# Reworked start-up and tail of the fused attention and expert kernel: earlier chunk and routing schedule, first-pair loads split over two DMA queues, PE warm-up bridge, and a six-bank score rotation after the last row maximum

A Trainium2 kernel in raw Bass, reviewed for correctness before it was run.

## The reference

~~~python
import numpy as np
import jax
import jax.numpy as jnp
def _softmax(x, axis=-1):
    return jax.nn.softmax(x, axis=axis)
def _gelu(x):
    return jax.nn.gelu(x, approximate=True)
def _silu(x):
    return jax.nn.silu(x)
def _sigmoid(x):
    return jax.nn.sigmoid(x)
def _layernorm(x, axis=-1, eps=1e-05):
    m = jnp.mean(x, axis=axis, keepdims=True)
    v = jnp.var(x, axis=axis, keepdims=True)
    return (x - m) / jnp.sqrt(v + eps)
def _scatter_add(tgt, idx, src, axis=0):
    return tgt.at[idx].add(src)
def _segment_sum(src, seg, n):
    return jax.ops.segment_sum(src, seg, n)
kernel_name = 'mk_prb_d1_jaxref_r8_9a3f7e'
def setup_inputs(seed: int=0):
    np.random.seed(seed)
    _w = jnp.asarray
    def _L0_attn_setup():
        import jax, jax.numpy as jnp
        import numpy as np
        B, S, E, H = (4, 256, 128, 16)
        D = E // H
        def _split_heads(x):
            b, s, _ = x.shape
            return x.reshape(b, s, H, D).transpose(0, 2, 1, 3)
        key = jax.random.key(seed)
        ks = jax.random.split(key, 6)
        scale = 1.0 / np.sqrt(E)
        return {'inputs': jax.random.normal(ks[0], (B, S, E), dtype=jnp.float32), 'Wq': jax.random.normal(ks[1], (E, E), dtype=jnp.float32) * scale, 'bq': jnp.zeros((E,), dtype=jnp.float32), 'Wk': jax.random.normal(ks[2], (E, E), dtype=jnp.float32) * scale, 'bk': jnp.zeros((E,), dtype=jnp.float32), 'Wv': jax.random.normal(ks[3], (E, E), dtype=jnp.float32) * scale, 'bv': jnp.zeros((E,), dtype=jnp.float32), 'Wo': jax.random.normal(ks[4], (E, E), dtype=jnp.float32) * scale, 'bo': jnp.zeros((E,), dtype=jnp.float32)}
    _L0_attn_in = _L0_attn_setup()
    def _L0_ffn_setup():
        import jax, jax.numpy as jnp
        import numpy as np
        TOP_K = 2
        key = jax.random.key(seed)
        k0, k1, k2, k3, k4 = jax.random.split(key, 5)
        B, S, D, H, E = (4, 256, 128, 256, 8)
        x = jax.random.normal(k0, (B, S, D), dtype=jnp.float32)
        router_w = jax.random.normal(k1, (E, D), dtype=jnp.float32) * D ** (-0.5)
        w_gate = jax.random.normal(k2, (E, D, H), dtype=jnp.float32) * D ** (-0.5)
        w_up = jax.random.normal(k3, (E, D, H), dtype=jnp.float32) * D ** (-0.5)
        w_down = jax.random.normal(k4, (E, H, D), dtype=jnp.float32) * H ** (-0.5)
        return {'x': x, 'router_w': router_w, 'w_gate': w_gate, 'w_up': w_up, 'w_down': w_down}
    _L0_ffn_in = _L0_ffn_setup()
    _d = {'L0_attn_inputs': _L0_attn_in['inputs'], 'L0_attn_Wq': _L0_attn_in['Wq'], 'L0_attn_bq': _L0_attn_in['bq'], 'L0_attn_Wk': _L0_attn_in['Wk'], 'L0_attn_bk': _L0_attn_in['bk'], 'L0_attn_Wv': _L0_attn_in['Wv'], 'L0_attn_bv': _L0_attn_in['bv'], 'L0_attn_Wo': _L0_attn_in['Wo'], 'L0_attn_bo': _L0_attn_in['bo'], 'L0_ffn_router_w': _L0_ffn_in['router_w'], 'L0_ffn_w_gate': _L0_ffn_in['w_gate'], 'L0_ffn_w_up': _L0_ffn_in['w_up'], 'L0_ffn_w_down': _L0_ffn_in['w_down']}
    _x0 = _d['L0_attn_inputs']
    _d['L0_attn_inputs'] = jax.random.normal(jax.random.fold_in(jax.random.key(seed), 1), (4, 1024, 128), dtype=_x0.dtype)
    del _x0
    return _d
def reference(L0_attn_inputs, L0_attn_Wq, L0_attn_bq, L0_attn_Wk, L0_attn_bk, L0_attn_Wv, L0_attn_bv, L0_attn_Wo, L0_attn_bo, L0_ffn_router_w, L0_ffn_w_gate, L0_ffn_w_up, L0_ffn_w_down):
    def _L0_attn_ref(inputs, Wq, bq, Wk, bk, Wv, bv, Wo, bo):
        import jax, jax.numpy as jnp
        import numpy as np
        B, S, E, H = (4, 256, 128, 16)
        D = E // H
        def _split_heads(x):
            b, s, _ = x.shape
            return x.reshape(b, s, H, D).transpose(0, 2, 1, 3)
        q = _split_heads(inputs @ Wq + bq)
        k = _split_heads(inputs @ Wk + bk)
        v = _split_heads(inputs @ Wv + bv)
        inv_sqrt_d = jnp.float32(1.0) / jnp.sqrt(jnp.float32(D))
        scores = jnp.einsum('bhqd,bhkd->bhqk', q, k) * inv_sqrt_d
        weights = jax.nn.softmax(scores, axis=-1)
        attn = jnp.einsum('bhqk,bhkd->bhqd', weights, v)
        attn = attn.transpose(0, 2, 1, 3).reshape(inputs.shape[0], -1, E)
        return attn @ Wo + bo
    def _L0_ffn_ref(x, router_w, w_gate, w_up, w_down):
        import jax, jax.numpy as jnp
        import numpy as np
        TOP_K = 2
        B, S, D = x.shape
        E = router_w.shape[0]
        xt = x.reshape(-1, D)
        logits = xt @ router_w.T
        topk_vals, topk_idx = jax.lax.top_k(logits, TOP_K)
        g = jax.nn.sigmoid(topk_vals)
        g = g / (g.sum(axis=-1, keepdims=True) + 1e-10)
        out = jnp.zeros_like(xt)
        for e in range(E):
            ge = jnp.sum(jnp.where(topk_idx == e, g, jnp.zeros_like(g)), axis=-1)
            h = jax.nn.silu(xt @ w_gate[e]) * (xt @ w_up[e])
            out = out + ge[:, None] * (h @ w_down[e])
        return out.reshape(B, S, D)
    x = L0_attn_inputs
    xn = _layernorm(x, axis=-1)
    x = x + _L0_attn_ref(xn, L0_attn_Wq, L0_attn_bq, L0_attn_Wk, L0_attn_bk, L0_attn_Wv, L0_attn_bv, L0_attn_Wo, L0_attn_bo) + _L0_ffn_ref(xn, L0_ffn_router_w, L0_ffn_w_gate, L0_ffn_w_up, L0_ffn_w_down)
    return x
_drawn_inputs = setup_inputs
def setup_inputs(seed=0):
    import zlib
    import numpy as np
    out = dict(_drawn_inputs(seed))
    spreads = {'L0_attn_bq': (0.0, 0.8),
     'L0_attn_bk': (0.0, 0.8),
     'L0_attn_bv': (0.0, 0.1),
     'L0_attn_bo': (0.0, 0.1)}
    factors = {}
    for name, (base, spread) in spreads.items():
        noise = np.random.default_rng([zlib.crc32(name.encode()), seed]).standard_normal(out[name].shape)
        drawn = base * np.exp(spread * noise) if base else spread * noise
        out[name] = jnp.asarray(drawn.astype(out[name].dtype))
    for name, factor in factors.items():
        out[name] = (out[name] * factor).astype(out[name].dtype)
    return out
~~~

## The kernel before

This version passed the check below.

Parts that the change does not touch are left out, as marked.

~~~python
from contextlib import ExitStack
import numpy as np
import concourse.bass as bass
from concourse import mybir
F32 = mybir.dt.float32
F32R = mybir.dt.float32r
I32 = mybir.dt.int32
U32 = mybir.dt.uint32
BF16 = mybir.dt.bfloat16
ALU = mybir.AluOpType
ACT = mybir.ActivationFunctionType
AX = mybir.AxisListType
P = 128
B, S, E = 4, 1024, 128
H = 16
D = E // H
NE = 8
F = 256
T = B * S
NT = T // P
CH = 512
NC = T // CH
TPC = CH // P
KT = S // P
NP = B * H // 2
PPB = H // 2
U = NP * KT
ROWS_M = 34
ROWS_S = 36
VC = D + 1
LX = 11
LV = 2
NPB = 4
NQ = 4
XW = E + 5
SCALE = float(np.float32(1.0) / np.sqrt(np.float32(D)))
EPS = 1e-5
BIG = 1.7e38
WARM = 24
TOP = -4096
TILES = 2 * NT + NE
FF0 = 44
LOADS = 16 * 8
STEPS = ((0, 0, 1, 0), (0, 1, 1, 1), (1, 0, 0, 0), (1, 1, 0, 1))
def cluster_unit(c):
    return FF0 + 11 * c // 4
CL_AT = {cluster_unit(c): c for c in range(TILES + 2)}
MT_AT = {KT * p + KT - LX: p for p in range(NP)}
EV_AT = {KT * p + KT - 1 + LV: p for p in range(NP)}
OT_AT = {KT * p + KT + LV: p for p in range(NP)}
AT_AT = {KT * (PPB * b + PPB) + LV + 2: b for b in range(B)}
YO_AT = {KT * (PPB * b + PPB) + LV + 3: b for b in range(B)}
UNITS = range(-LX, U + LV + 4)
REST = range(2, NC)
CHUNK_AT = {}
for _c in REST:
    for _job, _step in (("turn", 4 * (_c - 2)), ("lg", 4 * (_c - 2) + 2), ("q", 8 * (_c - 2) + 3), ("k", 8 * (_c - 2) + 5),
                        ("v", 8 * (_c - 2) + 7)):
        CHUNK_AT.setdefault((_step // 4 - LX, _step % 4), []).append((_job, _c))
UPPER_AT = {2 * (c - 2) + 1 - LX: c for c in REST}
LOGITS_AT = NC - 2 - LX
ROUTE_AT = {r - 4: r for r in range(12)}
SUM_AT = {U - 4 + b: b for b in range(B)}
RANKS_AT = 0
def numbers():
    s_no, x_no = {}, {}
    for job in (("turn", 0), ("turn", 1), ("q", 0), ("k", 0), ("v", 0), ("q", 1), ("k", 1), ("v", 1)):
        s_no[job] = len(s_no)
    for u in UNITS:
        for n, (mh, _, sh, q) in enumerate(STEPS):
            for job in CHUNK_AT.get((u, n), ()):
                if job[0] != "lg":
                    s_no[job] = len(s_no)
            if n == 2 and u in CL_AT:
                c = CL_AT[u]
                s_no["rows", c] = len(s_no)
                if 1 <= c <= TILES:
                    s_no["gu", c - 1] = len(s_no)
            if 0 <= u < U:
                s_no["score", u, sh, q] = len(s_no)
            if 0 <= u + LX < U and ("max", u + LX, mh) not in x_no:
                x_no["max", u + LX, mh] = len(x_no)
        if u in MT_AT:
            s_no["shift", MT_AT[u]] = len(s_no)
        if u in OT_AT:
            x_no["out", OT_AT[u]] = len(x_no)
        if u == RANKS_AT:
            x_no["ranks",] = len(x_no)
        for a in range(2):
            if u in AT_AT:
                s_no["at", AT_AT[u], a] = len(s_no)
            if u in YO_AT:
                s_no["yo", YO_AT[u], a] = len(s_no)
    return s_no, x_no
S_NO, X_NO = numbers()
def build(nc, x, Wq, bq, Wk, bk, Wv, bv, Wo, bo, router_w, w_gate, w_up, w_down, out):
    ctx = ExitStack()
    with ctx:
        ctx.enter_context(nc.allow_non_contiguous_dma(reason="bias columns"))
        def sb(name, shape, dt=F32):
            return ctx.enter_context(nc.sbuf_tensor(name, shape, dt))
        def sem(name):
            return ctx.enter_context(nc.semaphore(name))
        def sems(name, n=2):
            return [sem(f"{name}{k}") for k in range(n)]
        def dram(name, shape, dt):
            return nc.dram_tensor(name, shape, dt).ap()
# ... lines 108 to 151 left out
        rw_in = sb("rw_in", [NE, E])
        ident = sb("ident", [P, P])
        rank = sb("rank", [P, NE])
        before = sb("before", [P, P], BF16)
        ones = sb("ones", [P, P], BF16)
        ones_f = sb("ones_f", [P, NE * NT])
        steps_i = sb("steps_i", [P, TILES], I32)
        steps = sb("steps", [P, TILES])
        stats = sb("stats", [P, NT, 6])
        mom = sb("mom", [P, 6, NT])
        lg = sb("lg", [P, NT, NE])
        gm = sb("gm", [P, 8, 2, NT])
        chosen = sb("chosen", [P, NE, NT], BF16)
        counts = sb("counts", [P, 6, NE])
        tile_f = sb("tile_f", [P, TILES])
        tile_expert = sb("tile_expert", [P, TILES], I32)
        slot_f = sb("slot_f", [P, 2, NT])
        slot = sb("slot", [P, 2, NT], U32)
        ps = ctx.enter_context(nc.psum_tensor("ps", [P, 8, CH], F32))
        x_t = x.rearrange("b (m p) e -> p (b m) e", p=P)
        out_t = out.rearrange("b (m p) e -> p (b m) e", p=P)
        def s_bank(j):
            return j % 3
        def x_bank(i):
            return 3 + 2 * (i % 2)
        x_in, proj_in, small_in, wo_in = sems("x_in", B), sem("proj_in"), sem("small_in"), sem("wo_in")
        ident_step, const_step, before_step, steps_ready = (sem(n) for n in ("ident_step", "const_step", "before_step", "steps_ready"))
        zeros_ready, zeros_stored, pads_ready, pv_zero = (
            sem(n) for n in ("zeros_ready", "zeros_stored", "pads_ready", "pv_zero"))
        stat_done, mom_step, var_ready, std_ready, rstd_ready = (sem(n) for n in ("stat_done", "mom_step", "var_ready", "std_ready", "rstd_ready"))
        rw_T, rw_ready, bv_ready, bo_ps, bo_ready = (sem(n) for n in ("rw_T", "rw_ready", "bv_ready", "bo_ps", "bo_ready"))
        xn_ready, xn_rest, lg_ps, id_ready, acc_set, added = (sem(n) for n in ("xn_ready", "xn_rest", "lg_ps", "id_ready", "acc_set", "added"))
        lg_ready, hi_ready, lo_ready = (sem(n) for n in ("lg_ready", "hi_ready", "lo_ready"))
        parts_stored = sems("parts_stored", NC)
        chosen_ready, gexp_in, gexp_out, routed, rows_ready = (sem(n) for n in (
            "chosen_ready", "gexp_in", "gexp_out", "routed", "rows_ready"))
        scattered, acc_in, sum_step = sem("scattered"), sems("acc_in", B), sem("sum_step")
        qk_in, s_filled, s_read, x_filled, x_read = sems("qk_in", NQ), sem("s_filled"), sem("s_read"), sem("x_filled"), sem("x_read")
        pv_done, o_out, recip_ready = sem("pv_done"), sem("o_out"), sem("recip_ready")
        m_step, m_split, m_in = sem("m_step"), sem("m_split"), sems("m_in")
# ... lines 192 to 194 left out
        def s_full(*job):
            return S_NO[job] + 1
        def x_full(*job):
            return X_NO[job] + 1
        block = ctx.enter_context(nc.Block())
        @block.sync
        def _(sp):
            def load_x(b):
                n = NT // B
                sp.dma_start(x_sb[:, b * n:(b + 1) * n, 0:E], x_t[:, b * n:(b + 1) * n, :]).then_inc(x_in[b], 16)
            load_x(0)
            sp.dma_start(wq[:, :], Wq).then_inc(proj_in, 16)
            sp.dma_start(wk[:, :], Wk).then_inc(proj_in, 16)
            sp.dma_start(wv[:, :], Wv).then_inc(proj_in, 16)
            for b in range(1, B):
                load_x(b)
            def store_parts(c):
                s, t = c % 2, slice(c * CH, (c + 1) * CH)
                sp.wait_ge(hi_ready, 2 * c + 1)
                sp.dma_start(q_dram[:, 0, :, t], hi_st[:, s, 0, :]).then_inc(parts_stored[c], 16)
                sp.wait_ge(hi_ready, 2 * c + 2)
                for k in (0, 2):
                    sp.dma_start(k_dram[:, k, :, t], hi_st[:, s, 1, :]).then_inc(parts_stored[c], 16)
                sp.wait_ge(lo_ready, 2 * c + 1)
                sp.dma_start(q_dram[:, 1, :, t], lo_st[:, s, 0, :]).then_inc(parts_stored[c], 16)
                sp.wait_ge(lo_ready, 2 * c + 2)
                sp.dma_start(k_dram[:, 1, :, t], lo_st[:, s, 1, :]).then_inc(parts_stored[c], 16)
            def load_pair(p):
                s, b, h0 = p % NQ, p // PPB, 2 * (p % PPB)
                if p >= NQ:
                    sp.wait_ge(s_filled, s_full("score", KT * (p - NQ) + KT - 1, 0, 1))
                for c in range(2 * b, 2 * b + 2):
                    sp.wait_ge(parts_stored[c], 80)
                t = slice(b * S, (b + 1) * S)
                for h in range(2):
                    for a in range(2):
                        r = slice(64 * h + 16 * a, 64 * h + 16 * a + 16)
                        sp.dma_start(qk[s][r, 0, :].bitcast(F32),
                                     q_dram[h0 + h, :, :, t].rearrange("k d t -> (k d) t")).then_inc(qk_in[s], 16)
                        sp.dma_start(qk[s][r, 1, :].bitcast(F32),
                                     k_dram[h0 + h, a:a + 2, :, t].rearrange("k d t -> (k d) t")).then_inc(qk_in[s], 16)
            def shift_rows(p):
                sp.wait_ge(s_read, s_full("shift", p))
                for h in range(2):
                    sp.dma_start(qk[p % NQ][64 * h + 34:64 * h + 36, 0, :].bitcast(F32),
                                 m_rows[16 * h:16 * h + 16, p % 2, :]).then_inc(m_in[p % 2], 16)
            def expert_of(t):
                return nc.values_load(tile_expert[0:1, t:t + 1], engines=[mybir.EngineType.SP], min_val=0, max_val=NE - 1,
                                      skip_runtime_bounds_check_because="it counts how many of seven ends are passed")
            def load_gate_up(t):
# ... lines 245 to 304 left out
        def _(pool):
            pool.memset(ident[:, :], 0.0).then_inc(ident_step, 1)
            pool.wait_ge(ident_step, 1)
            pool.affine_select(out=ident[:, :], in_=ident[:, :], compare_op=ALU.not_equal, fill=1.0, base=0,
                               pattern=[[-1, P]], channel_multiplier=1).then_inc(ident_step, 1)
            pool.wait_ge(ident_step, 2)
            for s in range(NQ):
                for h in range(2):
                    for z in range(2):
                        pool.memset(qk[s][64 * h + 32:64 * h + 36, z, :].bitcast(F32), float(z)).then_inc(pads_ready, 1)
                        pool.wait_ge(pads_ready, 4 * s + 2 * h + z + 1)
            pool.iota(steps_i[:, :], [[1, TILES]], base=0, channel_multiplier=0).then_inc(steps_ready, 1)
# ... lines 317 to 327 left out
            def lower(c):
                s = c % 2
                pool.wait_ge(parts_stored[c - 2], 80)
                for z in range(2):
                    pool.wait_ge(hi_ready, 2 * c + z + 1)
                    pool.tensor_tensor(lo_st[:, s, z, :], qk_st[:, s, z, :], hi_st[:, s, z, :], ALU.subtract).then_inc(lo_ready, 1)
            pieces = slots_dram.rearrange("(a p c) e -> a p (c e)", p=P, c=8)
            pool.wait_ge(qk_in[0], LOADS)
            pool.wait_ge(zeros_ready, 1)
            for k in range(TILES // 8):
# ... lines 338 to 348 left out
            def gate_of(t):
                s = t % 4
                pool.wait_ge(xg_in[s], 16 * (t // 4 + 1))
                if t >= 4:
                    pool.wait_ge(s_read, s_full("rows", t - 2))
                pool.tensor_scalar(gate_is[:, 0, :], xg[:, s, E:E + 2], tile_f[:, t:t + 1], None, ALU.is_equal).then_inc(gate_step, 1)
                pool.wait_ge(gate_step, 3 * t + 1)
                pool.tensor_tensor(gate_is[:, 1, :], gate_is[:, 0, :], xg[:, s, E + 2:E + 4], ALU.mult).then_inc(gate_step, 1)
                pool.wait_ge(gate_step, 3 * t + 2)
                pool.tensor_scalar(ids[:, s:s + 1], xg[:, s, E + 4:E + 5], rows_f[:, 0:1], None, ALU.max).then_inc(gate_step, 1)
                pool.wait_ge(gate_step, 3 * t + 3)
                pool.tensor_tensor(gate[:, s:s + 1], gate_is[:, 1, 0:1], gate_is[:, 1, 1:2], ALU.add).then_inc(gate_ready, 1)
                pool.wait_ge(gate_ready, t + 1)
            def hidden(t):
                s = t % 2
                pool.wait_ge(s_read, s_full("gu", t))
                pool.tensor_tensor(gxu[:, :], gu[:, s, 0, :], gu[:, s, 1, :], ALU.mult).then_inc(hid_step, 1)
                pool.tensor_scalar(th[:, s, :], th[:, s, :], 1.0, 0.5, ALU.add, ALU.mult).then_inc(hid_step, 1)
# ... lines 367 to 371 left out
            def add_result(t):
                pool.wait_ge(s_read, s_full("rows", t + 2))
                if t == 0:
                    pool.wait_ge(acc_set, 32)
# ... lines 376 to 386 left out
        def _(act):
# ... lines 388 to 404 left out
            def take_turn(c):
                j = S_NO["turn", c]
                act.wait_ge(s_filled, j + 1)
                act.activation(xnT[:, c, :], ps[:, s_bank(j), :], ACT.Copy).then_inc(s_read, 1)
            def take_q(c):
                j = S_NO["q", c]
                if c >= 2:
                    act.wait_ge(lo_ready, 2 * c - 2)
                act.wait_ge(s_filled, j + 1)
                act.activation(qk_st[:, c % 2, 0, :], ps[:, s_bank(j), :], ACT.Identity, bias=bcol[:, 3:4], scale=SCALE).then_inc(s_read, 1)
            def take_k(c):
                j = S_NO["k", c]
                act.wait_ge(s_filled, j + 1)
                act.activation(qk_st[:, c % 2, 1, :], ps[:, s_bank(j), :], ACT.Identity, bias=bcol[:, 1:2]).then_inc(s_read, 1)
            def take_v(c):
                j = S_NO["v", c]
                act.wait_ge(s_filled, j + 1)
                act.activation(v_all[:, c * TPC:(c + 1) * TPC, :, 0:D],
                               ps[:, s_bank(j), :].rearrange("p (n h d) -> p n h d", h=H, d=D), ACT.Copy).then_inc(s_read, 1)
            def take_chunk_job(job, c):
                if job == "turn":
                    take_turn(c)
                    if c + 1 < NC:
                        norm(c + 1)
                if job == "q":
                    take_q(c)
                if job == "k":
                    take_k(c)
                if job == "v":
                    take_v(c)
            root(0)
            act.wait_ge(rw_T, 1)
            act.activation(rw_cols[:, :], ps[:, 7, 0:NE], ACT.Copy).then_inc(rw_ready, 1)
            act.wait_ge(const_step, NE + 2)
            take_turn(0)
            take_turn(1)
            take_q(0)
            take_k(0)
            take_v(0)
            take_q(1)
            take_k(1)
            take_v(1)
            root(1)
            norm(2)
            def gate_exp():
                act.wait_ge(gexp_in, 1)
                act.activation(gm[:, 2], gm[:, 1], ACT.Exp).then_inc(gexp_out, 1)
            def weights(u, h, q):
                if u >= NPB:
                    act.wait_ge(pv_done, u - NPB + 1)
                j = S_NO["score", u, h, q]
                act.wait_ge(s_filled, j + 1)
                act.activation(probs[:, u % NPB, q, h, :], ps[:, s_bank(j), :], ACT.Exp).then_inc(s_read, 1)
            def take_out(p):
                act.wait_ge(pv_done, KT * p + KT)
                if p >= 2:
                    act.wait_ge(x_filled, x_full("out", p - 2))
                act.activation(o_sb[:, p % 2, :], ps[:, 7, :], ACT.Copy).then_inc(o_out, 1)
            def take_shift(p):
                j = S_NO["shift", p]
                act.wait_ge(s_filled, j + 1)
                if p >= 2:
                    act.wait_ge(m_in[p % 2], 32 * (p // 2))
                act.activation(m_rows[:, p % 2, :], ps[0:32, s_bank(j), 0:P], ACT.Copy).then_inc(s_read, 1)
            def take_rows(c):
                j = S_NO["rows", c]
                act.wait_ge(s_filled, j + 1)
                if c < TILES:
# ... lines 473 to 475 left out
                if c >= 2:
# ... lines 477 to 480 left out
                    ins = act.activation(result[:, t % 3, :], ps[:, s_bank(j), P:P + E], ACT.Copy, scale=gate[:, t % 4:t % 4 + 1])
                ins.then_inc(s_read, 1)
            def take_gu(t):
                j, s = S_NO["gu", t], t % 2
                act.wait_ge(s_filled, j + 1)
                if t >= 2:
                    act.wait_ge(hid_ready, t - 1)
                act.activation(th[:, s, :], ps[:, s_bank(j), 0:F], ACT.Tanh, scale=0.5)
                act.activation(gu[:, s, :, :].rearrange("p a f -> p (a f)"), ps[:, s_bank(j), :], ACT.Copy).then_inc(s_read, 1)
            def take_attn(b, a):
                j = S_NO["at", b, a]
                act.wait_ge(s_filled, j + 1)
                if b >= 1:
                    act.wait_ge(s_filled, s_full("yo", b - 1, a))
                act.activation(attn_T[:, a * TPC:(a + 1) * TPC, :].rearrange("p n q -> p (n q)"), ps[:, s_bank(j), :], ACT.Copy).then_inc(s_read, 1)
            def take_proj(b, a):
                j, n = S_NO["yo", b, a], (2 * b + a) * TPC
                if b == 0 and a == 0:
                    act.wait_ge(rows_ready, 4)
                    act.wait_ge(zeros_stored, 16 * (TILES // 8))
                act.wait_ge(s_filled, j + 1)
                act.activation(y_acc[:, n:n + TPC, :].rearrange("p n q -> p (n q)"), ps[:, s_bank(j), :], ACT.Copy).then_inc(s_read, 1)
            for u in UNITS:
                if u == RANKS_AT:
                    gate_exp()
                for n, (_, _, h, q) in enumerate(STEPS):
                    for job in CHUNK_AT.get((u, n), ()):
                        take_chunk_job(*job)
                    if n == 2 and u in CL_AT:
                        take_rows(CL_AT[u])
                        if 1 <= CL_AT[u] <= TILES:
                            take_gu(CL_AT[u] - 1)
                    if 0 <= u < U:
                        weights(u, h, q)
                if u == LOGITS_AT:
                    act.wait_ge(lg_ps, NC)
                    act.activation(lg[:, :, :].rearrange("p n e -> p (n e)"), ps[:, 7, 0:NT * NE], ACT.Copy).then_inc(lg_ready, 1)
                if u in EV_AT:
                    take_out(EV_AT[u])
                if u in MT_AT:
                    take_shift(MT_AT[u])
                for a in range(2):
                    if u in AT_AT:
                        take_attn(AT_AT[u], a)
                    if u in YO_AT and YO_AT[u] < B - 1:
                        take_proj(YO_AT[u], a)
        @block.vector
        def _(dve):
# ... lines 529 to 549 left out
            def norm(c):
                for j in range(TPC):
                    n = c * TPC + j
                    dve.tensor_scalar(x_sb[:, n, 0:E], x_sb[:, n, 0:E], mom[:, 0, n:n + 1], mom[:, 1, n:n + 1],
                                      ALU.subtract, ALU.mult).then_inc(xn_ready, 1)
            def upper(c):
                s = c % 2
                if c >= 2:
                    dve.wait_ge(parts_stored[c - 2], 80)
                for z in range(2):
                    dve.wait_ge(s_read, s_full("qk"[z], c))
                    dve.tensor_scalar(hi_st[:, s, z, :].bitcast(I32), qk_st[:, s, z, :].bitcast(I32), TOP, None,
                                      ALU.bitwise_and).then_inc(hi_ready, 1)
                    if c < 2:
                        dve.wait_ge(hi_ready, 2 * c + z + 1)
                        dve.tensor_tensor(lo_st[:, s, z, :], qk_st[:, s, z, :], hi_st[:, s, z, :], ALU.subtract).then_inc(lo_ready, 1)
            def statistics(b):
                dve.wait_ge(x_in[b], 16)
                for n in range(b * NT // B, (b + 1) * NT // B):
                    dve.bn_stats(stats[:, n, :], x_sb[:, n, 0:E]).then_inc(stat_done, 1)
            statistics(0)
            dve.wait_ge(stat_done, NT // B)
            moments(slice(0, NT // B))
            dve.wait_ge(std_ready, 1)
            then(dve.reciprocal(mom[:, 1, 0:NT // B], mom[:, 4, 0:NT // B]))
            norm(0)
            norm(1)
            dve.wait_ge(small_in, 16 * 5)
            dve.tensor_scalar(bcol[:, 3:4], bcol[:, 0:1], SCALE, None, ALU.mult).then_inc(const_step, 1)
            dve.tensor_scalar(bv_bc[:, :], ones_f[:, 0:P], bcol[:, 2:3], None, ALU.mult).then_inc(bv_ready, 1)
            statistics(1)
            upper(0)
            statistics(2)
            upper(1)
            statistics(3)
            dve.wait_ge(stat_done, NT)
            rest = slice(NT // B, NT)
            moments(rest)
            dve.wait_ge(bo_ps, 1)
            dve.tensor_tensor(bo_row[:, :], bo_row[:, :], ps[:, 3, 0:E], ALU.add).then_inc(bo_ready, 1)
            dve.wait_ge(std_ready, 2)
            dve.reciprocal(mom[:, 1, rest], mom[:, 4, rest]).then_inc(rstd_ready, 1)
            dve.wait_ge(rstd_ready, 1)
            dve.scalar_tensor_tensor(mom[:, 5, rest], mom[:, 0, rest], -1.0, mom[:, 1, rest], ALU.mult, ALU.mult).then_inc(rstd_ready, 1)
            rank_bc = rank[:, :].rearrange("p (a e) -> p a e", a=1).broadcast_to([P, NT, NE])
            def bc(v):
                return v.rearrange("p (n a) -> p n a", a=1).broadcast_to([P, NT, NE])
            def col(k):
                return x_sb[:, :, E + k:E + k + 1].rearrange("p n a -> p (n a)")
            def largest(logits, k, part):
                if part == 0:
                    then(dve.tensor_reduce(gm[:, 0, k, :], logits, AX.X, ALU.max))
                    then(dve.tensor_tensor(gt[:, 0], logits, bc(gm[:, 0, k, :]), ALU.is_equal))
                    then(dve.tensor_tensor(gt[:, 0], gt[:, 0], rank_bc, ALU.mult))
                else:
                    then(dve.tensor_reduce(gm[:, 7, k, :], gt[:, 0], AX.X, ALU.max))
                    then(dve.tensor_tensor(gt[:, 1 + k], rank_bc, bc(gm[:, 7, k, :]), ALU.is_equal))
            def route(part):
# ... lines 608 to 625 left out
                if part == 4:
                    i = X_NO["ranks",]
                    dve.wait_ge(x_filled, i + 1)
                    then(dve.tensor_copy(per_tile, ps[:, x_bank(i), 0:NE * NT]))
                    dve.tensor_copy(in_tile, ps[:, x_bank(i) + 1, 0:NE * NT]).then_inc(x_read, 1)
                    dve.wait_ge(x_read, i + 1)
                if part == 5:
                    dve.wait_ge(steps_ready, 1)
# ... lines 634 to 671 left out
            def reduce(x, h):
# ... lines 673 to 675 left out
                dve.tensor_reduce(maxima[:, p % 2, qt, h:h + 1], ps[:, x_bank(i):x_bank(i) + 2, :].rearrange("p a k -> p (a k)"), AX.X, ALU.max,
                                  negate=True).then_inc(x_read, 1)
            def split_max(p):
                s = p % 2
                dve.wait_ge(x_read, x_full("max", KT * p + KT - 1, 1))
                if p >= 2:
                    dve.wait_ge(s_filled, s_full("shift", p - 2))
# ... lines 683 to 687 left out
            def divide(p):
# ... lines 689 to 695 left out
                for q in range(2):
                    ins = dve.tensor_tensor(attn[:, b % 2, q, :, 16 * hp:16 * hp + 16].rearrange("p n (h d) -> p n h d", d=D),
                                            o[:, :, q:4:2, 0:D],
                                            recip[:, s, :, q:4:2].rearrange("p n (h a) -> p n h a", a=1)
                                            .broadcast_to([P, TPC, 2, D]), ALU.mult)
                ins.then_inc(x_read, 1)
            def last_sum(a):
                j, n = S_NO["yo", B - 1, a], (2 * (B - 1) + a) * TPC
# ... lines 704 to 708 left out
            def sum_batch(b):
# ... lines 710 to 715 left out
                if b < B - 1:
                    dve.wait_ge(sum_step, b + 1)
                    dve.wait_ge(s_read, s_full("yo", b, 1))
                    dve.tensor_tensor(y_acc[:, n, :], y_acc[:, n, :], x_sb[:, n, 0:E], ALU.add).then_inc(y_ready, 1)
            for u in UNITS:
                if 0 <= u + LX < U:
                    for h in range(2):
                        reduce(u + LX, h)
                    if (u + LX) % KT == KT - 1:
                        split_max((u + LX) // KT)
                if u in UPPER_AT:
                    upper(UPPER_AT[u])
                if u == 0:
                    dve.wait_ge(lg_ready, 1)
                    dve.memset(ps[:, 7, :], 0.0).then_inc(pv_zero, 1)
                if u in OT_AT:
                    divide(OT_AT[u])
                if u in ROUTE_AT:
                    route(ROUTE_AT[u])
                if u in SUM_AT:
                    sum_batch(SUM_AT[u])
            for a in range(2):
                last_sum(a)
        @block.tensor
        def _(pe):
            pe.wait_ge(ident_step, 2)
            for _ in range(WARM):
                pe.matmul(ps[:, 6, 0:P], ident[:, :], ident[:, :], start=True, stop=True)
            def s_room(j):
                if j >= 3:
                    pe.wait_ge(s_read, j - 2)
                return s_bank(j)
            def turn_norm(c):
                if c < 2:
                    pe.wait_ge(xn_ready, (c + 1) * TPC)
                else:
                    pe.wait_ge(xn_rest, (c - 1) * TPC)
                bank = s_room(S_NO["turn", c])
                for j in range(TPC):
                    mm = pe.transpose(ps[:, bank, j * P:(j + 1) * P], x_sb[:, c * TPC + j, 0:E], ident[:, :])
                mm.then_inc(s_filled, 1)
            def project(job, c, weights):
                pe.wait_ge(s_read, s_full("turn", c))
                bank = s_room(S_NO[job, c])
                pe.matmul(ps[:, bank, :], weights[:, :], xnT[:, c, :], start=True, stop=True).then_inc(s_filled, 1)
            def project_v(c):
                bank = s_room(S_NO["v", c])
                for j in range(TPC):
                    mm = pe.matmul(ps[:, bank, j * E:(j + 1) * E], xnT[:, c, j * P:(j + 1) * P], wv[:, :], start=True, stop=True)
                mm.then_inc(s_filled, 1)
            def logits(c):
                pe.wait_ge(s_read, s_full("turn", c))
                for n in range(c * TPC, (c + 1) * TPC):
                    mm = pe.matmul(ps[:, 7, n * NE:(n + 1) * NE], xnT[:, c, (n - c * TPC) * P:(n - c * TPC + 1) * P], rw_cols[:, :],
                                   start=True, stop=True)
                mm.then_inc(lg_ps, 1)
            def chunk_job(job, c):
                if job == "turn":
                    turn_norm(c)
                if job == "lg":
                    logits(c)
                if job == "q":
                    project("q", c, wq)
                if job == "k":
                    project("k", c, wk)
                if job == "v":
                    project_v(c)
            pe.wait_ge(small_in, 16 * 5)
            pe.transpose(ps[:, 7, 0:NE], rw_in[:, :], ident[0:NE, 0:NE]).then_inc(rw_T, 1)
            turn_norm(0)
            turn_norm(1)
            pe.wait_ge(proj_in, 48)
            project("q", 0, wq)
            project("k", 0, wk)
            project_v(0)
            project("q", 1, wq)
            project("k", 1, wk)
            project_v(1)
            pe.wait_ge(rw_ready, 1)
            logits(0)
            logits(1)
            pe.wait_ge(wo_in, 16)
            pe.wait_ge(bv_ready, 1)
            pe.matmul(ps[:, 3, 0:E], bv_bc[:, :], wo[:, :], start=True, stop=True).then_inc(bo_ps, 1)
            pe.wait_ge(pads_ready, 4 * NQ)
            def ranks():
                pe.wait_ge(chosen_ready, 1)
                pe.wait_ge(before_step, 2)
                bank = x_room(X_NO["ranks",])
                pe.matmul(ps[:, bank, 0:NE * NT], ones[:, :], chosen[:, :, :].rearrange("p e n -> p (e n)"), start=True, stop=True)
                pe.matmul(ps[:, bank + 1, 0:NE * NT], before[:, :], chosen[:, :, :].rearrange("p e n -> p (e n)"),
                          start=True, stop=True).then_inc(x_filled, 1)
            def x_room(i):
                if i == 0:
                    pe.wait_ge(bo_ready, 1)
                if i >= 2:
                    pe.wait_ge(x_read, i - 1)
                return x_bank(i)
            def score(u, h, q):
                p, kt = u // KT, u % KT
                t, r = qk[p % NQ], slice(64 * h, 64 * h + ROWS_S)
                if kt == 0 and (h, q) == STEPS[0][2:]:
                    pe.wait_ge(m_in[p % 2], 32 * (p // 2 + 1))
                bank = s_room(S_NO["score", u, h, q])
                pe.matmul(ps[:, bank, :], t[r, 1, kt * P:(kt + 1) * P], t[r, 0, q * CH:(q + 1) * CH],
                          start=True, stop=True).then_inc(s_filled, 1)
            def find_max(x, h, k):
                p, qt = x // KT, x % KT
                t, r = qk[p % NQ], slice(64 * h, 64 * h + ROWS_M)
                if qt == 0 and h == 0 and k == 0:
                    pe.wait_ge(qk_in[p % NQ], LOADS * (p // NQ + 1))
                i = X_NO["max", x, h]
                if k == 0:
                    x_room(i)
                mm = pe.matmul(ps[:, x_bank(i) + k, :], t[r, 0, qt * P:(qt + 1) * P], t[r, 1, k * CH:(k + 1) * CH],
                               start=True, stop=True)
                if k == 1:
                    mm.then_inc(x_filled, 1)
            def weigh(v):
                p, kt = v // KT, v % KT
                pe.wait_ge(s_read, s_full("score", v, 0, 1))
                if kt == 0:
                    if p == 0:
                        pe.wait_ge(pv_zero, 1)
                    else:
                        pe.wait_ge(o_out, p)
                n, h0 = (p // PPB) * KT + kt, 2 * (p % PPB)
                for h in range(2):
                    for q in range(2):
# ... lines 845 to 848 left out
            def turn_shift(p):
                pe.wait_ge(m_split, p + 1)
                bank = s_room(S_NO["shift", p])
                pe.transpose(ps[0:32, bank, 0:P], m_parts[:, p % 2].rearrange("p h k t -> p (h k t)"), ident[:, :]).then_inc(s_filled, 1)
            def turn_out(p):
                pe.wait_ge(o_out, p + 1)
# ... lines 855 to 858 left out
            def down_and_rows(c):
# ... lines 860 to 867 left out
                if c < TILES:
                    pe.wait_ge(xg_in[c % 4], 16 * (c // 4 + 1))
                    mm = pe.transpose(ps[:, bank, 0:P], xg[:, c % 4, 0:E], ident[:, :])
                mm.then_inc(s_filled, 1)
            def gate_up(t):
                s = t % 2
                pe.wait_ge(gu_in[s], 32 * (t // 2 + 1))
                pe.wait_ge(s_read, s_full("rows", t))
                bank = s_room(S_NO["gu", t])
                for n in range(2 * F // P):
                    a, f = n // 2, n % 2
                    mm = pe.matmul(ps[:, bank, n * P:(n + 1) * P], gu_w[:, s, a, f * P:(f + 1) * P], xg_T[:, s, :],
                                   start=True, stop=True)
                mm.then_inc(s_filled, 1)
            def turn_attn(b, a):
                pe.wait_ge(x_read, x_full("out", PPB * b + PPB - 1))
                bank = s_room(S_NO["at", b, a])
                for n in range(TPC):
                    mm = pe.transpose(ps[:, bank, n * P:(n + 1) * P], attn[:, b % 2, a, n, :], ident[:, :])
                mm.then_inc(s_filled, 1)
            def project_attn(b, a):
                pe.wait_ge(s_read, s_full("at", b, a))
                bank = s_room(S_NO["yo", b, a])
                for n in range(TPC):
                    mm = pe.matmul(ps[:, bank, n * E:(n + 1) * E], attn_T[:, a * TPC + n, :], wo[:, :], start=True, stop=True)
                mm.then_inc(s_filled, 1)
            for u in UNITS:
                for n, (mh, k, sh, q) in enumerate(STEPS):
                    for job in CHUNK_AT.get((u, n), ()):
                        chunk_job(*job)
                    if n == 2 and u in CL_AT:
                        down_and_rows(CL_AT[u])
                        if 1 <= CL_AT[u] <= TILES:
                            gate_up(CL_AT[u] - 1)
                    if 0 <= u + LX < U:
                        find_max(u + LX, mh, k)
                    if 0 <= u < U:
                        score(u, sh, q)
                if 0 <= u - LV < U:
                    weigh(u - LV)
                if u in MT_AT:
                    turn_shift(MT_AT[u])
                if u in OT_AT:
                    turn_out(OT_AT[u])
                if u == RANKS_AT:
                    ranks()
                for a in range(2):
# ... lines 915 to 918 left out
_INS = ["L0_attn_inputs", "L0_attn_Wq", "L0_attn_bq", "L0_attn_Wk", "L0_attn_bk", "L0_attn_Wv", "L0_attn_bv",
        "L0_attn_Wo", "L0_attn_bo", "L0_ffn_router_w", "L0_ffn_w_gate", "L0_ffn_w_up", "L0_ffn_w_down"]
def kernel(**inputs):
# ... lines 922 to 925 left out
    for name in _INS:
        a = np.ascontiguousarray(inputs[name])
        arrays[name] = a
        args.append(nc.dram_tensor(name, a.shape, mybir.dt.from_np(a.dtype), kind="ExternalInput").ap())
    y = nc.dram_tensor("y", (B, S, E), F32, kind="ExternalOutput").ap()
# ... lines 931 to 933 left out
~~~

## The change

The change shortens the two ends of the kernel. At the start, chunk 2 is projected at once and the later chunks, the logits and the routing move earlier. The ACT queue takes one store of chunk 1 and half of the first pair's loads, and thirty dummy matmuls keep the PE clock up. At the end, once the last row maximum has been reduced, the freed maximum banks 4, 5 and 6 join the score rotation. The attention-output transposes stay in bank 3, and the score order alternates heads.

~~~diff
--- before.py
+++ after.py
@@ -36,13 +36,17 @@
 SCALE = float(np.float32(1.0) / np.sqrt(np.float32(D)))
 EPS = 1e-5
 BIG = 1.7e38
 WARM = 24
+BRIDGE = 30
 TOP = -4096
 TILES = 2 * NT + NE
 FF0 = 44
 LOADS = 16 * 8
 STEPS = ((0, 0, 1, 0), (0, 1, 1, 1), (1, 0, 0, 0), (1, 1, 0, 1))
+LAST_STEPS = ((0, 0, 1, 0), (0, 1, 0, 0), (1, 0, 1, 1), (1, 1, 0, 1))
+def steps_of(u):
+    return LAST_STEPS if u >= LAST_S else STEPS
 def cluster_unit(c):
     return FF0 + 11 * c // 4
 CL_AT = {cluster_unit(c): c for c in range(TILES + 2)}
 MT_AT = {KT * p + KT - LX: p for p in range(NP)}
@@ -51,24 +55,25 @@
 AT_AT = {KT * (PPB * b + PPB) + LV + 2: b for b in range(B)}
 YO_AT = {KT * (PPB * b + PPB) + LV + 3: b for b in range(B)}
 UNITS = range(-LX, U + LV + 4)
 REST = range(2, NC)
-CHUNK_AT = {}
-for _c in REST:
-    for _job, _step in (("turn", 4 * (_c - 2)), ("lg", 4 * (_c - 2) + 2), ("q", 8 * (_c - 2) + 3), ("k", 8 * (_c - 2) + 5),
-                        ("v", 8 * (_c - 2) + 7)):
+CHUNK_AT = {(-LX, 0): [(_job, 2) for _job in ("turn", "lg", "q", "k", "v")]}
+for _c in range(3, NC):
+    for _job, _step in (("turn", 4 * (_c - 3)), ("lg", 4 * (_c - 3) + 2), ("q", 8 * (_c - 3) + 3), ("k", 8 * (_c - 3) + 5),
+                        ("v", 8 * (_c - 3) + 7)):
         CHUNK_AT.setdefault((_step // 4 - LX, _step % 4), []).append((_job, _c))
-UPPER_AT = {2 * (c - 2) + 1 - LX: c for c in REST}
-LOGITS_AT = NC - 2 - LX
-ROUTE_AT = {r - 4: r for r in range(12)}
+UPPER_AT = {max(2 * (c - 3), -1) + 1 - LX: c for c in REST}
+LOGITS_AT = NC - 4 - LX
+ROUTE_AT = {r - 5: r for r in range(12)}
 SUM_AT = {U - 4 + b: b for b in range(B)}
-RANKS_AT = 0
+RANKS_AT = -1
+LAST_S = U - LX
 def numbers():
     s_no, x_no = {}, {}
     for job in (("turn", 0), ("turn", 1), ("q", 0), ("k", 0), ("v", 0), ("q", 1), ("k", 1), ("v", 1)):
         s_no[job] = len(s_no)
     for u in UNITS:
-        for n, (mh, _, sh, q) in enumerate(STEPS):
+        for n, (mh, _, sh, q) in enumerate(steps_of(u)):
             for job in CHUNK_AT.get((u, n), ()):
                 if job[0] != "lg":
                     s_no[job] = len(s_no)
             if n == 2 and u in CL_AT:
@@ -169,12 +174,15 @@
         slot = sb("slot", [P, 2, NT], U32)
         ps = ctx.enter_context(nc.psum_tensor("ps", [P, 8, CH], F32))
         x_t = x.rearrange("b (m p) e -> p (b m) e", p=P)
         out_t = out.rearrange("b (m p) e -> p (b m) e", p=P)
+        first_wide = S_NO["score", LAST_S, LAST_STEPS[0][2], LAST_STEPS[0][3]]
+        wide = [first_wide % 3, (first_wide + 1) % 3, (first_wide + 2) % 3, 4, 5, 6]
         def s_bank(j):
-            return j % 3
+            return j % 3 if j < first_wide else wide[(j - first_wide) % 6]
         def x_bank(i):
-            return 3 + 2 * (i % 2)
+            return 3 + 2 * (i % 2) if i <= last_max else 3
+        last_max = X_NO["max", U - 1, 1]
         x_in, proj_in, small_in, wo_in = sems("x_in", B), sem("proj_in"), sem("small_in"), sem("wo_in")
         ident_step, const_step, before_step, steps_ready = (sem(n) for n in ("ident_step", "const_step", "before_step", "steps_ready"))
         zeros_ready, zeros_stored, pads_ready, pv_zero = (
             sem(n) for n in ("zeros_ready", "zeros_stored", "pads_ready", "pv_zero"))
@@ -212,9 +220,9 @@
                 s, t = c % 2, slice(c * CH, (c + 1) * CH)
                 sp.wait_ge(hi_ready, 2 * c + 1)
                 sp.dma_start(q_dram[:, 0, :, t], hi_st[:, s, 0, :]).then_inc(parts_stored[c], 16)
                 sp.wait_ge(hi_ready, 2 * c + 2)
-                for k in (0, 2):
+                for k in (0, 2) if c != 1 else (0,):
                     sp.dma_start(k_dram[:, k, :, t], hi_st[:, s, 1, :]).then_inc(parts_stored[c], 16)
                 sp.wait_ge(lo_ready, 2 * c + 1)
                 sp.dma_start(q_dram[:, 1, :, t], lo_st[:, s, 0, :]).then_inc(parts_stored[c], 16)
                 sp.wait_ge(lo_ready, 2 * c + 2)
@@ -225,9 +233,9 @@
                     sp.wait_ge(s_filled, s_full("score", KT * (p - NQ) + KT - 1, 0, 1))
                 for c in range(2 * b, 2 * b + 2):
                     sp.wait_ge(parts_stored[c], 80)
                 t = slice(b * S, (b + 1) * S)
-                for h in range(2):
+                for h in range(2) if p > 0 else (0,):
                     for a in range(2):
                         r = slice(64 * h + 16 * a, 64 * h + 16 * a + 16)
                         sp.dma_start(qk[s][r, 0, :].bitcast(F32),
                                      q_dram[h0 + h, :, :, t].rearrange("k d t -> (k d) t")).then_inc(qk_in[s], 16)
@@ -443,10 +451,18 @@
             take_v(0)
             take_q(1)
             take_k(1)
             take_v(1)
+            act.wait_ge(hi_ready, 4)
+            act.dma_start(k_dram[:, 2, :, CH:2 * CH], hi_st[:, 1, 1, :]).then_inc(parts_stored[1], 16)
             root(1)
             norm(2)
+            act.wait_ge(parts_stored[0], 80)
+            act.wait_ge(parts_stored[1], 80)
+            for a in range(2):
+                r = slice(64 + 16 * a, 64 + 16 * a + 16)
+                act.dma_start(qk[0][r, 0, :].bitcast(F32), q_dram[1, :, :, 0:S].rearrange("k d t -> (k d) t")).then_inc(qk_in[0], 16)
+                act.dma_start(qk[0][r, 1, :].bitcast(F32), k_dram[1, a:a + 2, :, 0:S].rearrange("k d t -> (k d) t")).then_inc(qk_in[0], 16)
             def gate_exp():
                 act.wait_ge(gexp_in, 1)
                 act.activation(gm[:, 2], gm[:, 1], ACT.Exp).then_inc(gexp_out, 1)
             def weights(u, h, q):
@@ -502,9 +518,9 @@
                 act.activation(y_acc[:, n:n + TPC, :].rearrange("p n q -> p (n q)"), ps[:, s_bank(j), :], ACT.Copy).then_inc(s_read, 1)
             for u in UNITS:
                 if u == RANKS_AT:
                     gate_exp()
-                for n, (_, _, h, q) in enumerate(STEPS):
+                for n, (_, _, h, q) in enumerate(steps_of(u)):
                     for job in CHUNK_AT.get((u, n), ()):
                         take_chunk_job(*job)
                     if n == 2 and u in CL_AT:
                         take_rows(CL_AT[u])
@@ -578,10 +594,10 @@
             dve.tensor_scalar(bcol[:, 3:4], bcol[:, 0:1], SCALE, None, ALU.mult).then_inc(const_step, 1)
             dve.tensor_scalar(bv_bc[:, :], ones_f[:, 0:P], bcol[:, 2:3], None, ALU.mult).then_inc(bv_ready, 1)
             statistics(1)
             upper(0)
+            upper(1)
             statistics(2)
-            upper(1)
             statistics(3)
             dve.wait_ge(stat_done, NT)
             rest = slice(NT // B, NT)
             moments(rest)
@@ -741,9 +757,13 @@
             pe.wait_ge(ident_step, 2)
             for _ in range(WARM):
                 pe.matmul(ps[:, 6, 0:P], ident[:, :], ident[:, :], start=True, stop=True)
             def s_room(j):
-                if j >= 3:
+                if j >= first_wide + 6:
+                    pe.wait_ge(s_read, j - 5)
+                elif j >= first_wide + 3:
+                    pe.wait_ge(x_read, last_max + 1)
+                elif j >= 3:
                     pe.wait_ge(s_read, j - 2)
                 return s_bank(j)
             def turn_norm(c):
                 if c < 2:
@@ -790,8 +810,10 @@
             project_v(0)
             project("q", 1, wq)
             project("k", 1, wk)
             project_v(1)
+            for _ in range(BRIDGE):
+                pe.matmul(ps[:, 6, 0:P], ident[:, :], ident[:, :], start=True, stop=True)
             pe.wait_ge(rw_ready, 1)
             logits(0)
             logits(1)
             pe.wait_ge(wo_in, 16)
@@ -813,9 +835,9 @@
                 return x_bank(i)
             def score(u, h, q):
                 p, kt = u // KT, u % KT
                 t, r = qk[p % NQ], slice(64 * h, 64 * h + ROWS_S)
-                if kt == 0 and (h, q) == STEPS[0][2:]:
+                if kt == 0 and (h, q) == steps_of(u)[0][2:]:
                     pe.wait_ge(m_in[p % 2], 32 * (p // 2 + 1))
                 bank = s_room(S_NO["score", u, h, q])
                 pe.matmul(ps[:, bank, :], t[r, 1, kt * P:(kt + 1) * P], t[r, 0, q * CH:(q + 1) * CH],
                           start=True, stop=True).then_inc(s_filled, 1)
@@ -891,9 +913,9 @@
                 for n in range(TPC):
                     mm = pe.matmul(ps[:, bank, n * E:(n + 1) * E], attn_T[:, a * TPC + n, :], wo[:, :], start=True, stop=True)
                 mm.then_inc(s_filled, 1)
             for u in UNITS:
-                for n, (mh, k, sh, q) in enumerate(STEPS):
+                for n, (mh, k, sh, q) in enumerate(steps_of(u)):
                     for job in CHUNK_AT.get((u, n), ()):
                         chunk_job(*job)
                     if n == 2 and u in CL_AT:
                         down_and_rows(CL_AT[u])
~~~

## The check

The check is the build for the chip, then a run in the instruction-level simulator with its race detector on. The run must end, and the outputs must be finite and agree with the reference within bounds. The ways it can end:

A. it passes
B. a data race: two accesses to the same memory (SBUF, PSUM or DRAM) that nothing orders, a PSUM bank conflict among them
C. a semaphore race: a wait that different increments can meet, or an increment or clear that is not ordered with a wait and can change what the wait sees
D. deadlock or hang: instructions wait on each other for ever, whether the build finds the cycle, the simulator stops, or the run times out
E. NaN or inf turns up in an output or on the way
F. wrong values: finite, but they differ from the reference by more than the check allows
G. a read of memory that was never written or still holds another tile's data, or an access out of bounds
H. the build refuses the kernel: no space, an operand or instruction that the hardware rules do not allow, or a check of the builder such as low-precision accumulation
I. the chip stops the program with an error

## The review, before the run

**Numbers.** U = 256 and LX = 11, so `LAST_S` = 245. The last cluster sits at 44 + 803//4 = 244, so the first S job of unit 245 is score (1,0), and that is `first_wide`. The last maximum (x = 255, h = 1) is issued in unit 244. Before it come 512 maxima, one ranks entry and outputs 0 to 29, so `last_max` = 542. After it only two X entries remain: output 30 (i = 543, unit 250) and output 31 (i = 544, unit 258).

**S banks.**
- Jobs fw to fw+2 keep the old rotation and wait `s_read` j-2. Safe.
- Jobs fw+3 to fw+5 take banks 4, 5 and 6 after `pe.wait_ge(x_read, last_max + 1)`, so every maximum has been read. Safe.
- Jobs from fw+6 wait `s_read` j-5, so job j-6 has been read. Safe.
- `numbers`, PE and ACT all use `steps_of(u)`. Score (0,1) stays last and (1,0) first, so the waits in `weigh`, `load_pair` and `score` still name the right job.

**X banks, the least trusted place.** `x_bank` now returns `3 + 2 * (i % 2) if i <= last_max else 3`, so outputs 30 and 31 share bank 3. `x_room` is unchanged: `if i >= 2: pe.wait_ge(x_read, i - 1)`. That wait proves entry i-2 was read, which suits two alternating slots but not one.
- Output 30 asks for `x_read` ≥ 542, which alone would not cover maximum 542, also in bank 3. The earlier `s_room` wait for 543 covers it.
- Output 31 asks for `x_read` ≥ 543, which covers entries 0 to 542. `divide(30)` makes the count 544, so its bank 3 reads are not covered. The wait needed is 544.

Another path from `divide(30)` to `turn_out(31)` was sought.
- `o_out` 32 comes from `take_out(31)`, which waits `pv_done` and `x_filled` of output 29. Both are PE increments.
- `weights` waits `pv_done` and `s_filled`. `weigh` and `score` wait `s_read`, an ACT increment in this stretch.
- The last `m_in` and `m_split` waits belong to pair 31, before unit 250.
- The next PE wait on DVE progress is `x_full("out", PPB * b + PPB - 1)` in `turn_attn`, after the overwrite.

The few hidden lines of `turn_out` have room for the bank, the transposes and the increment, hardly for another wait. So the DVE read of output 30 and the PE write of output 31 are unordered. About eight units lie between them, so values should come out right. A detector that credits a wait only with the increments it requires will report the pair. One that credits every increment already seen would miss it.

**First pair.** `parts_stored[1]` gets four SP stores and one ACT store, 80 in all. `qk_in[0]` gets 64 from SP and 64 from ACT, which is `LOADS`. The waits that matter are for full totals, so mixing queues is not ambiguous. The ACT store waits `hi_ready` 4, the second half of `upper(1)`. `upper(3)` overwrites that buffer only after `parts_stored[1]` reaches 80. ACT's slices match the h = 1 slices of `load_pair(0)`.

**Start-up order.**
- PE and ACT walk the same list at (-11, 0): turn, q, k, v of chunk 2, then turn 3.
- `norm(3)` follows `take_turn(2)`, so PE's `xn_rest` wait of 8 is met.
- `upper(2)` at -11 and `upper(3)` at -10 find q and k already issued by PE.
- `take_q(4)` waits `lo_ready` 6, which needs `upper(2)` and Pool's `lower(2)`. No cycle was found.
- Logits 7 is at (-7, 2), its evacuation at -7 and route 0 at -5.
- `RANKS_AT` and `ROUTE_AT` both move by one unit, so X numbering and consumption agree.

**Bridge.** The dummy matmuls write bank 6 before any maximum uses it, on PE itself. Safe.

**Shapes and numerics.** Dtypes, shapes and arithmetic are unchanged. The new ACT DMAs repeat SP forms.

Chances: A 25%, B 66%, C 3%, D 3%, E 0.5%, F 1%, G 0.5%, H 0.5%, I 0.5%.

Forecast: B.

## The result

The version failed with a data race.

~~~text
PsumBankConflict: PSUM bank conflict (core 0): PE WRITE(ps) and the earlier DVE READ(ps) both use PSUM bank 3, partitions 0-31, and nothing orders them: the earlier instruction is DVE instruction #807 and engine PE is only synchronized with DVE instructions through #804. Two engines may not access one 2048-byte PSUM bank within the same 32-partition quadrant at the same time, reads included and whether or not their bytes overlap (here partitions 0-127 on DVE and 0-127 on PE): the bank is one single-ported RAM per partition and the hardware does not arbitrate. On trn2 the NEFF runs to completion and NRT reports TRAINIUM_NC_ERROR_TYPE_PSUM_COLLISION (NRT_EXEC_COMPLETED_WITH_ERR, code 1004), a colliding read can return corrupted data and a colliding Activation or DVE write is mostly dropped; measured for every pairing of a PE write, an Activation read or write and a DVE read or write in one block, clean across quadrants and across banks. Order the two with a semaphore wait, or put them on different banks. (neuron-cc's scheduler fences such pairs, in a pass concourse does not run; Tile serializes the accesses to each PSUM bank.)
Prior Instruction I-9718 : DVE TensorTensor out=[dt.float32@attn_set+1632:[[2048, 128], [128, 4], [1, 16]]] in=[dt.float32@ps_set+1568:[[4096, 128], [64, 8], [1, 8]], dt.float32@recip_set+1:[[32, 128], [2, 8], [0, 8]]] op=AluOpType.mult  update:S[x_read]++1
Current Instruction I-16315 :  PE Matmult wait:S[x_read]>=543 out=[dt.float32@ps_set+1536:[[4096, 128], [1, 128]]] in=[dt.float32@ident_set:[[128, 128], [1, 128]], dt.float32@o_sb_set+512:[[1024, 128], [1, 128]]] start_tensor_calc=True stop_tensor_calc=True is_transpose=True tile_size=(128, 128) tile_position=(0, 0) 
~~~

## The repair

A later version passed the same check. Against the failing version:

~~~diff
--- before.py
+++ after.py
@@ -824,19 +824,21 @@
                 pe.wait_ge(chosen_ready, 1)
                 pe.wait_ge(before_step, 2)
                 bank = x_room(X_NO["ranks",])
                 pe.matmul(ps[:, bank, 0:NE * NT], ones[:, :], chosen[:, :, :].rearrange("p e n -> p (e n)"), start=True, stop=True)
                 pe.matmul(ps[:, bank + 1, 0:NE * NT], before[:, :], chosen[:, :, :].rearrange("p e n -> p (e n)"),
                           start=True, stop=True).then_inc(x_filled, 1)
             def x_room(i):
                 if i == 0:
                     pe.wait_ge(bo_ready, 1)
-                if i >= 2:
+                if i > last_max:
+                    pe.wait_ge(x_read, i)
+                elif i >= 2:
                     pe.wait_ge(x_read, i - 1)
                 return x_bank(i)
             def score(u, h, q):
                 p, kt = u // KT, u % KT
                 t, r = qk[p % NQ], slice(64 * h, 64 * h + ROWS_S)
                 if kt == 0 and (h, q) == steps_of(u)[0][2:]:
                     pe.wait_ge(m_in[p % 2], 32 * (p // 2 + 1))
                 bank = s_room(S_NO["score", u, h, q])
                 pe.matmul(ps[:, bank, :], t[r, 1, kt * P:(kt + 1) * P], t[r, 0, q * CH:(q + 1) * CH],
~~~

## Why

**The fault.** The change puts the last two attention outputs in one bank, but the wait that guards them still fits two alternating banks.

Before the change `x_bank` returned `3 + 2 * (i % 2)` for every entry, so entry i shared its bank with entry i-2. The line `pe.wait_ge(x_read, i - 1)` requires i-1 increments, which prove that entries 0 to i-2 have been read. That was exactly enough.

The new line is `return 3 + 2 * (i % 2) if i <= last_max else 3`. Past `last_max`, an entry's predecessor in bank 3 is i-1, not i-2. The safe count there is i, and `x_room` was left at i-1.

**The arithmetic.** X entries are numbered in PE order. Up to and including the last maximum there are 512 maxima, one ranks entry and outputs 0 to 29. That is 543 entries, so `last_max` = 542. Output 30 is then entry 543, at unit 8·30 + 10 = 250, and output 31 is entry 544, at unit 258.

- Entry 543 asks for `x_read` ≥ 542. Its predecessor in bank 3 is maximum 542, whose read brings the count to 543. The wait alone is one short, but `pe.wait_ge(x_read, last_max + 1)` in `s_room`, earlier on PE, already asked for 543.
- Entry 544 asks for `x_read` ≥ 543. `divide(30)` raises the count to 544 with its last instruction, so nothing covers its reads of bank 3.

**The message fits line by line.**
- The PE instruction is a transpose with `wait:S[x_read]>=543` into `ps_set+1536`, which is 3·512, the start of bank 3. It reads `o_sb_set+512`, the odd half of `o_sb`, as output 31 does.
- The DVE instruction reads `ps_set+1568`, also in bank 3. It writes `attn_set+1632` = 1024 + 512 + 6·16, which is b % 2 = 1, q = 1, hp = 6. With the PE wait of 543 that is batch 3, pair 30: the second `tensor_tensor` of `divide(30)`, the one that increments `x_read`.
- PE is known to be past DVE instruction #804 only. A likely reading is that #804 ends `split_max(31)`, learned through `m_split` in `turn_shift(31)` at unit 245, and that #805 to #807 are `divide(30)`. Both bodies are partly left out, so this is not settled.

**The repair.** Two added lines do the work: `if i > last_max:` with `pe.wait_ge(x_read, i)`. Entry 544 now waits for 544, which only the end of `divide(30)` can supply. Entry 543 now waits for 543, which `s_room` had already established, so that wait is redundant but makes the rule local. The old wait moves under `elif i >= 2:` unchanged for entries up to `last_max`.

This cures the fault: the DVE reads finish before PE overwrites the bank. It adds no cycle. PE fills output 30 at unit 250, DVE consumes it in `divide(30)`, and PE waits for that at unit 258.

The printed repair touches nothing else and the repaired version passed. So the waits of the wider S rotation, the ACT queue's share of the first loads, the bridge matmuls and the earlier routing needed no repair. The wider rotation matters only in that it takes bank 5, which leaves both outputs in bank 3.

**Not settled.** The run does not show whether the two accesses overlapped in simulated time or whether any value was wrong. The time cost of the stronger wait is not shown.

## On a chip

It could do harm if DVE fell far enough behind: PE would overwrite output 30 before `divide(30)` had read it. The Trainium skill's page "PSUM — Partial Sum Buffer" and the tool message say that a PE write meeting a DVE read in one bank and quadrant raises a collision error (status 1004) and can corrupt the read. About eight units separate the two in the schedule, so it may seldom or never happen; no chip run is shown.

## The review in hindsight

The forecast was right, and for the right cause. The deciding step compared the new bank map with the guard that had not changed: "That wait proves entry i-2 was read, which suits two alternating slots but not one." It then gave the failing count, 543 asked where 544 is needed, which is the wait in the message.

It also looked for any other path from `divide(30)` to `turn_out(31)` before settling on a race. Before that search it had noted that entry 543 is covered by the `s_room` wait, so it named the right one of the two entries.

One small slip: "Before it come 512 maxima" counts the last maximum among those that precede it. The 543 entries include it, and `last_max` = 542 is right all the same.

The 25% left on a pass rested mainly on how the detector credits waits. The message answers that for this pair: it states how far PE "is only synchronized" and objects.

## What to carry to other kernels

When a buffer map goes from n rotating slots to fewer, recompute every wait that encodes the rotation depth. A wait of i-1 guards two slots, while one slot needs i. Check each entry after the switch separately: here the first was covered by a wait elsewhere and the second was not. Distance in the schedule is not an order, and the race detector reported a pair about eight units apart.
